# A change to a kernel

A Trainium2 kernel in raw Bass. Each change is traced through the code before it is run; then its result is given, and at the end why.

## The inputs

The reference program's inputs, by name, type and shape:

~~~text
L0_attn_x: float32 [16, 512, 128]
L0_attn_Wq: float32 [1024, 128]
L0_attn_Wk: float32 [256, 128]
L0_attn_Wv: float32 [256, 128]
L0_attn_Wo: float32 [128, 1024]
L0_attn_qA: float32 [8, 128]
L0_attn_qB: float32 [1024, 8]
L0_attn_kA: float32 [8, 128]
L0_attn_kB: float32 [256, 8]
L0_attn_vA: float32 [8, 128]
L0_attn_vB: float32 [256, 8]
L0_attn_oA: float32 [8, 1024]
L0_attn_oB: float32 [128, 8]
L0_ffn_router_w: float32 [128, 64]
L0_ffn_router_b: float32 [64]
L0_ffn_w1: float32 [64, 128, 32]
L0_ffn_b1: float32 [64, 32]
L0_ffn_w2: float32 [64, 32, 128]
L0_ffn_b2: float32 [64, 128]
L0_ffn_sw1: float32 [2, 128, 256]
L0_ffn_sb1: float32 [2, 256]
L0_ffn_sw2: float32 [2, 256, 128]
L0_ffn_sb2: float32 [2, 128]
~~~

## The kernel

This version passes the check below. Parts that the changes do not touch are left out, as marked.

~~~python
from contextlib import ExitStack
import concourse.bass as bass
from concourse import mybir
F32 = mybir.dt.float32
F32R = mybir.dt.float32r
ALU = mybir.AluOpType
ACT = mybir.ActivationFunctionType
AX_X = mybir.AxisListType.X
P = 128
NQ, NKV, HD, RANK = 16, 4, 64, 8
HALF = HD // 2
NE, EH, TOPK = 64, 32, 8
ES, HS = 2, 256
EPS = 1e-5
LORA_SCALE = 16 / RANK
QK_SCALE = HD ** -0.5
class Batch:
    def __init__(self, const, reg=None):
        self.const, self.reg = const, reg
        self.parity = const % 2
    def plus(self, n):
        return Batch(self.const + n, self.reg)
    def index(self):
        return self.const if self.reg is None else self.reg * 2 + self.const
    def nth(self, per_batch, k):
        base = self.const * per_batch + k
        return base if self.reg is None else self.reg * (2 * per_batch) + base
    def has(self, per_batch, k):
        return self.const * per_batch + k > 0
def layer_program(nc, ctx, args, x1_dram, out):
    (x, Wq, Wk, Wv, Wo, qA, qB, kA, kB, vA, vB, oA, oB, router_w, router_b,
     w1, b1, w2, b2, sw1, sb1, sw2, sb2, cos_t, sin_t, ident_d, sel_d, sel_m_d, one_hot_d, low_rows_d, spread_d) = args
    NB, S, D = x.shape
    TT = S // P
    PAIRS = NQ // 2
    GP = PAIRS // NKV
    PERIODS = PAIRS * TT // 2
    AHEAD = 5
    ALL = NB * PERIODS
    QKV = (NQ + 2 * NKV) * HD
    OCH = QKV // P
    PROJ = TT * (QKV // 512)
    EC = NE * EH // P
    EPC = P // EH
    SC = ES * HS // P
    CHUNKS = EC + SC
    LEAD = 4
    RING = LEAD + 1
    assert D == P and S == 512 and NB % 2 == 0 and NB >= 4 and CHUNKS % RING == 0
    assert (2 * (NB - 1)) % 3 == 0 and PERIODS == 16
    def sb(name, shape, dt=F32):
        return ctx.enter_context(nc.sbuf_tensor(name, shape, dt))
    def psum(name):
        return ctx.enter_context(nc.psum_tensor(name, [P, 512], F32))
    def sem(name):
        return ctx.enter_context(nc.semaphore(name))
    def next_tensor():
        return (nc.sbuf_base + 31) // 32 * 32
# ... lines 59 to 69 left out
    wqkv_hi = sb("wqkv_hi", [P, QKV], F32R)
    wqkv_lo = sb("wqkv_lo", [P, QKV], F32R)
    at_work = next_tensor()
    xt_hi = sb("xt_hi", [P, S], F32R)
    xt_lo = sb("xt_lo", [P, S], F32R)
# ... lines 75 to 82 left out
    O_RING = PAIRS + 2
    o_t = sb("o_t", [P, O_RING, S])
    wo_hi = sb("wo_hi", [P, PAIRS, D], F32R)
    wo_lo = sb("wo_lo", [P, PAIRS, D], F32R)
    o_hi = sb("o_hi", [P, 2, S], F32R)
    o_lo = sb("o_lo", [P, 2, S], F32R)
# ... lines 89 to 108 left out
    def over(start, *tensors):
        placed = []
        for name, shape, dt in tensors:
            placed.append(nc.alloc_sbuf_tensor_at(name, shape, dt, offset=start))
            size = 4
            for n in shape[1:]:
                size *= n
            start += size
        return placed
# ... lines 118 to 178 left out
    ps_pair = [ctx.enter_context(nc.psum_tensor(f"ps_pair{i}", [P, 2, 512], F32)) for i in range(2)]
    ps_out = psum("ps_out")
    ps_prep = psum("ps_prep")
    ps_post = psum("ps_post")
# ... lines 183 to 199 left out
    max_done = sem("max_done")
    max_turned = sem("max_turned")
    max_ready = sem("max_ready")
    pv_done = sem("pv_done")
    add_done = sem("add_done")
    half_added = sem("half_added")
    sums_done = sem("sums_done")
    o_copied = sem("o_copied")
    x_loaded = sem("x_loaded")
    prep_pe = sem("prep_pe")
    prep_free = sem("prep_free")
    prep_dve = sem("prep_dve")
    prep_stat = sem("prep_stat")
    prep_rstd = sem("prep_rstd")
    prep_chain = sem("prep_chain")
    post_chain = sem("post_chain")
    xt_hi_done = sem("xt_hi_done")
    roped = sem("roped")
    rope_sum = sem("rope_sum")
    stacked_hi = sem("stacked_hi")
    stacked = sem("stacked")
    spread_done = sem("spread_done")
    y_turned = sem("y_turned")
    inv_done = sem("inv_done")
    inv_hi_done = sem("inv_hi_done")
    inv_lo_done = sem("inv_lo_done")
    scaled = sem("scaled")
    o_high = sem("o_high")
    o_low = sem("o_low")
    projected = sem("projected")
    y_copied = sem("y_copied")
    post_stat = sem("post_stat")
    post_rstd = sem("post_rstd")
    x_again_loaded = sem("x_again_loaded")
    post_dve = sem("post_dve")
    x1_done = sem("x1_done")
    x1_stored = sem("x1_stored")
    loaded_small = sem("loaded_small")
    loaded_w1 = sem("loaded_w1")
    loaded_w2 = sem("loaded_w2")
    loaded_spread = sem("loaded_spread")
    set_pe2 = sem("set_pe2")
    set_act2 = sem("set_act2")
    set_dve2 = sem("set_dve2")
    xe_loaded = sem("xe_loaded")
    norm_dve = sem("norm_dve")
    norm_stat = sem("norm_stat")
    norm_rstd = sem("norm_rstd")
    norm_chain = sem("norm_chain")
    ye_chain = sem("ye_chain")
    prep_pe2 = sem("prep_pe2")
    xe_copied = sem("xe_copied")
    split_dve = sem("split_dve")
    route_dve = sem("route_dve")
    route_exp = sem("route_exp")
    weight_ready = sem("weight_ready")
    up_done = sem("up_done")
    activated = sem("activated")
    weighted = sem("weighted")
    gated_hi_done = sem("gated_hi_done")
    gated_lo_done = sem("gated_lo_done")
# ... lines 261 to 269 left out
    def step(s):
        t = s // 2 % PERIODS
        return t // 2, 2 * (t % 2) + s % 2
    def q_of(b, pair, part):
        return q_block[(2 * b + pair // 4) % 3][:, part, pair % 4, :]
    def tile_and_columns(n):
        return (n, 2) if n < TT else ((n - TT) % TT, (n - TT) // TT)
    PROJ_AT = [r for r in range(PERIODS - 1) if r % 4 != 3]
    TURN_AT = [((r + 1, 3), (r + 2, 2), (r + 1, 3))[r % 4] for r in PROJ_AT[:-1]] + [(PERIODS, 3)]
# ... lines 279 to 281 left out
        if n + 1 < PROJ:
            first_jobs.append(("proj", n + 1))
        first_jobs.append(("turn", n))
    prep_jobs = {(4 * g - 2, 3): ("max", g, 0) for g in range(1, ALL // 4)}
    for c in range(1, NB):
        first = (c - 1) * PERIODS
        prep_jobs[first - 1, 3] = ("x", c, 0)
        for n in range(PROJ):
            prep_jobs[first + PROJ_AT[n], 1] = ("proj", c, n)
            prep_jobs[first + TURN_AT[n][0], TURN_AT[n][1]] = ("turn", c, n)
    prep_order = sorted(prep_jobs)
    assert len(prep_order) == ALL // 4 - 1 + (NB - 1) * (1 + 2 * PROJ)
    counted = [(0,) + job for job in first_jobs] + [(c, kind, n) for kind, c, n in (prep_jobs[at] for at in prep_order) if kind != "max"]
    position = {job: k for k, job in enumerate(counted)}
    def prepared(c, job):
        return position[(c,) + job] + 1
    def job_at(t, side):
        return prep_jobs.get((t, side), (None, 0, 0))
    def prep_bank(c, job):
        if c == 0 and job[0] == "proj":
            return half_bank[job[1] % 3]
        if c == 0 and job[0] == "turn":
            return (half_bank[3], ps_sum[:])[job[1] % 2]
        return ps_prep[:]
    X_STATS, X_NORM = 13, 14
    INV_HI = 1
    SPREAD = 2
    O_SPLIT = 5
    O_PROJ = 6
    Y_COPY, Y_NORMED = 14, 15
    def spread_at(r, side):
        pair = 2 * (r - SPREAD) + (side == 4)
        return pair if 0 <= pair < PAIRS else None
    def spread_bank(pair, alone):
        return half_bank[pair % 4] if alone else ps_post[:]
    def lora_of(o):
        return 0 if o < 8 else 1 if o < 10 else 2
    ROUTER_AT = {"stats": -8, "out": -6, "turn": -4, "split": -3, "logits": -2, "shift": -1, "exp": 0, "probs": 1,
                 "top": 2, "match": 3, "pick": 4, "weigh": 5, "low": 6, "turn_weights": 9, "copy": 10}
    ROUTER_FIRST = {"stats": 0, "out": 2, "turn": 4, "split": 5, "logits": 5, "shift": 6, "exp": 7, "probs": 8,
                    "top": 9, "match": 10, "pick": 11, "weigh": 12, "low": 13, "turn_weights": 14, "copy": 14}
    Y_TURN, Y_STATS, Y_NORM, Y_SUM = 2, 7, 9, 11
    ROUTE_PE = 3
    ROUTE = 11
    A_BIAS, A_BIAS_SPLIT, A_W1_SPLIT, A_SPREAD_COPY, A_W2_SPLIT = 1, 2, 3, 8, 9
    A_STATS, A_NORM, A_TURN, A_LOGITS, A_SHIFT, A_PICK, A_TURN_W = 10, 11, 12, 12, 13, 14, 15
    PIECES = CHUNKS * P // 512
    SET_DVE = 4 + 4 * PIECES
    x_tiles = x.rearrange("b (t p) d -> p (b t) d", p=P)
    x1_tiles = x1_dram.rearrange("b (t p) d -> p (b t) d", p=P)
    out_tiles = out.rearrange("b (t p) d -> p (b t) d", p=P)
    block = ctx.enter_context(nc.Block())
    def slots(slot):
        for n in range(NB):
            slot(Batch(n), left=NB - 1 - n, first=n == 0)
    def routed(b, c, stage):
        at = ROUTER_AT[stage]
        if b.const == 0 and c == ROUTER_FIRST[stage]:
            return Batch(1)
        if at < 0 and c == at + CHUNKS and b.const + 2 < NB:
            return b.plus(2)
        if at >= 0 and c == at and b.const > 0 and b.const + 1 < NB:
            return b.plus(1)
        return None
    @block.sync
    def _(sp):
# ... lines 348 to 366 left out
        def load_x(c):
            sp.wait_ge(prep_dve, c.nth(1, 0))
            sp.dma_start(x_in[:], x_tiles[:, bass.ds(c.index() * TT, TT), :]).then_inc(x_loaded, 16)
        def store_x1(a):
            sp.wait_ge(x1_done, a.nth(1, 1))
            sp.dma_start(x1_tiles[:, bass.ds(a.index() * TT, TT), :], x1).then_inc(x1_stored, 16)
        def load_x_again(a):
            if a.has(1, 0):
                sp.wait_ge(x1_done, a.nth(1, 0))
            sp.dma_start(x_again[:], x_tiles[:, bass.ds(a.index() * TT, TT), :]).then_inc(x_again_loaded, 16)
        def load_x1(c):
            sp.wait_ge(norm_dve, c.nth(1, 0))
            sp.dma_start(x_in[:], x1_tiles[:, bass.ds(c.index() * TT, TT), :]).then_inc(xe_loaded, 16)
        def load_again(a):
            if a.has(1, 0):
                sp.wait_ge(out_done, a.nth(1, 0))
            sp.dma_start(xe_again[:], x1_tiles[:, bass.ds(a.index() * TT, TT), :]).then_inc(xe_again_loaded, 16)
        def store(a):
            sp.wait_ge(out_done, a.nth(1, 1))
            sp.dma_start(out_tiles[:, bass.ds(a.index() * TT, TT), :], out_sb[:]).then_inc(out_stored, 16)
        def load_experts():
            sp.wait_ge(stacked, PROJ * NB)
            sp.dma_start(w1_sb[:, 0:EC * P].rearrange("d (e h) -> d e h", e=NE), w1.rearrange("e d h -> d e h")).then_inc(loaded_w1, 16)
            sp.dma_start(w1_sb[:, EC * P:CHUNKS * P].rearrange("d (e h) -> d e h", e=ES), sw1.rearrange("e d h -> d e h")).then_inc(loaded_w1, 16)
            sp.dma_start(w2_sb[:, 0:EC * D].rearrange("p (c d) -> p c d", d=D), w2.rearrange("(c e) h d -> (e h) c d", e=EPC)).then_inc(loaded_w2, 16)
            sp.dma_start(w2_sb[:, EC * D:CHUNKS * D].rearrange("p (c d) -> p c d", d=D), sw2.rearrange("e (c h) d -> h (e c) d", h=P)).then_inc(loaded_w2, 16)
        def load_spread():
            sp.wait_ge(pv_done, ALL - PERIODS)
            sp.dma_start(spread_raw[:], spread_d).then_inc(loaded_spread, 16)
        def load_first_x1():
            sp.wait_ge(x1_stored, 16)
            sp.wait_ge(set_dve2, 4 + 2 * PIECES)
            sp.dma_start(x_in[:], x1_tiles[:, 0:TT, :]).then_inc(xe_loaded, 16)
        def slot(b, left=0, first=False):
            if left >= 2:
                load_x(b.plus(2))
            if not left:
                load_experts()
                load_spread()
                load_first_x1()
            if not first:
                load_x_again(b.plus(-1))
                store_x1(b.plus(-1))
        def experts_slot(b, left=0, first=False):
            if left >= 2:
                load_x1(b.plus(2))
            if not first:
                load_again(b.plus(-1))
                store(b.plus(-1))
# ... lines 416 to 428 left out
    def _(pool):
# ... lines 430 to 432 left out
        def rstd_of(which, b, stat, done, chain, chain_value):
            pool.wait_ge(stat, b.nth(1, 1))
            nc.gpsimd.tensor_tensor(rstd[:, which, :], mean_var[:, which, :, 1], eps[:], ALU.add).then_inc(chain, 1)
            pool.wait_ge(chain, chain_value)
            nc.gpsimd.tensor_tensor(rstd[:, which, :], rstd[:, which, :], minus_half[:], ALU.pow).then_inc(done, 1)
# ... lines 438 to 450 left out
        def add_probs(t):
# ... lines 452 to 457 left out
            if t % 2 == 0:
                nc.gpsimd.tensor_tensor(total, probs[:, at, :, :], probs[:, at + 1, :, :], ALU.add).then_inc(add_done, 1)
            else:
                pool.wait_ge(exp_done, 2 * t + 1)
                pool.wait_ge(add_done, t)
                nc.gpsimd.tensor_tensor(total, total, probs[:, at, :, :], ALU.add).then_inc(half_added, 1)
                pool.wait_ge(exp_done, 2 * t + 2)
                pool.wait_ge(half_added, t // 2 + 1)
                nc.gpsimd.tensor_tensor(total, total, probs[:, at + 1, :, :], ALU.add).then_inc(add_done, 1)
        def out_low(a, pair):
            n = a * PAIRS + pair
            pool.wait_ge(o_high, n + 1)
            if n >= 2:
                pool.wait_ge(projected, n - 1)
            nc.gpsimd.tensor_tensor(o_lo[:, n % 2, :], o_t[:, n % O_RING, :], o_hi[:, n % 2, :].bitcast(F32),
                                    ALU.subtract).then_inc(o_low, 1)
        def gate_lo(b, c):
            pool.wait_ge(gated_hi_done, b.nth(CHUNKS, c + 1))
            if b.has(CHUNKS, c + 1 - RING):
                pool.wait_ge(down_done, b.nth(CHUNKS, c + 1 - RING))
            nc.gpsimd.tensor_tensor(gated_lo[:, c % RING, :], gated[:, c % RING, :], gated_hi[:, c % RING, :].bitcast(F32),
                                    ALU.subtract).then_inc(gated_lo_done, 1)
        def slot(b):
            for r in range(PERIODS):
# ... lines 482 to 492 left out
                if kind == "proj":
                    rotate(c, n)
        def experts_slot(b, left=0, first=False):
            for c in range(CHUNKS):
                if c + LEAD < CHUNKS:
                    gate_lo(b, c + LEAD)
                elif left:
                    gate_lo(b.plus(1), c + LEAD - CHUNKS)
                n = routed(b, c, "stats")
                if n:
                    rstd_of(2, n, norm_stat, norm_rstd, norm_chain, n.const + 1)
                if not first and c == Y_STATS:
                    rstd_of(3, b.plus(-1), post_stat2, post_rstd2, ye_chain, b.const)
# ... lines 506 to 512 left out
        for pair in range(PAIRS):
# ... lines 514 to 520 left out
    def _(act):
        def x_hi(c):
            act.wait_ge(prep_pe, prepared(c, ("x", 0)))
            nc.scalar.activation(xt_hi[:], ps_prep[:], ACT.Copy).then_inc(xt_hi_done, 1)
        def stack_hi(c, n):
            tt, col = tile_and_columns(n)
            cols = slice(tt * P, tt * P + P)
            act.wait_ge(prep_pe, prepared(c, ("turn", n)))
            bank = prep_bank(c, ("turn", n))
            if col < 2:
# ... lines 531 to 536 left out
            if c >= 2 and tt == 0:
                act.wait_ge(st_done, 2 * (c - 1) * PERIODS)
            nc.scalar.activation(k_pair[c % 2][:, :, 0, cols], bank.rearrange("p (h t) -> p h t", h=NKV), ACT.Copy).then_inc(stacked_hi, 1)
        def exp(s):
            act.wait_ge(st_done, s + 1)
            t = s // 2
            if s % 2 == 0 and t >= 2:
                act.wait_ge(pv_done, t - 1)
                act.wait_ge(add_done, t - 1)
            nc.scalar.activation(probs[:, s % 4, :, :], ps_pair[s % 2][:], ACT.Exp).then_inc(exp_done, 1)
        def copy_max(g):
            act.wait_ge(max_turned, g + 1)
            nc.scalar.activation(max_rows[:, g % 2, :], ps_prep[:], ACT.Copy).then_inc(max_ready, 1)
        def copy_out(n):
            act.wait_ge(pv_done, 2 * n + 2)
            if n >= O_RING:
                act.wait_ge(o_low, n + 1 - O_RING)
            nc.scalar.activation(o_t[:, n % O_RING, :], ps_out[:], ACT.Copy).then_inc(o_copied, 1)
        def inverse_hi(a):
            act.wait_ge(inv_done, a + 1)
            nc.scalar.activation(inv_hi[:], inv_sum[:], ACT.Copy).then_inc(inv_hi_done, 1)
        def out_hi(a, pair):
            n = a * PAIRS + pair
            act.wait_ge(scaled, n + 1)
            if n >= 2:
                act.wait_ge(projected, n - 1)
            nc.scalar.activation(o_hi[:, n % 2, :], o_t[:, n % O_RING, :], ACT.Copy).then_inc(o_high, 1)
        def copy_y(a):
            act.wait_ge(projected, (a + 1) * PAIRS)
            if a > 0:
                act.wait_ge(x1_stored, 16 * a)
            nc.scalar.activation(y_t[:], ps_post[:], ACT.Copy).then_inc(y_copied, 1)
        def copy_xe(c):
            act.wait_ge(prep_pe2, c.nth(ROUTE_PE, 1))
            if c.has(2, 0):
                act.wait_ge(split_dve, c.nth(2, 0))
            nc.scalar.activation(xe_t[:], ps_prep[:], ACT.Copy).then_inc(xe_copied, 1)
        def activate(b, c):
            act.wait_ge(up_done, b.nth(CHUNKS, c + 1))
            if c < EC:
                if b.has(EC, max(c + 1 - RING, 0)):
                    act.wait_ge(weighted, b.nth(EC, max(c + 1 - RING, 0)))
                dst = hidden
            else:
                act.wait_ge(gated_lo_done, b.nth(CHUNKS, c + 1 - RING))
                dst = gated
            nc.scalar.activation(dst[:, c % RING, :], ps_hidden[c % 2], ACT.Silu, bias=bias_cols[:, c:c + 1]).then_inc(activated, 1)
        def gate_hi(b, c):
            if c < EC:
                act.wait_ge(weighted, b.nth(EC, c + 1))
            else:
                act.wait_ge(activated, b.nth(CHUNKS, c + 1))
            if b.has(CHUNKS, c + 1 - RING):
                act.wait_ge(down_done, b.nth(CHUNKS, c + 1 - RING))
            nc.scalar.activation(gated_hi[:, c % RING, :], gated[:, c % RING, :], ACT.Copy).then_inc(gated_hi_done, 1)
        def exponentials(c):
            act.wait_ge(route_dve, c.nth(ROUTE, 3))
            nc.scalar.activation(expo[:], logits[:], ACT.Exp).then_inc(route_exp, 1)
        def copy_ye(b):
            act.wait_ge(down_done, b.nth(CHUNKS, CHUNKS))
            if b.has(1, 0):
                act.wait_ge(post_pe2, b.nth(1, 0))
            nc.scalar.activation(ye_t[:], ps_y[b.parity][:], ACT.Identity, bias=sb2_sum[:, 0:1]).then_inc(ye_copied, 1)
        def slot(b):
            last = b == NB - 1
            for r in range(PERIODS):
# ... lines 603 to 628 left out
                if t % 2 == 0 and t > 0:
                    copy_out(t // 2 - 1)
        def experts_slot(b, left=0, first=False):
            for c in range(CHUNKS):
                if c + LEAD < CHUNKS:
# ... lines 634 to 670 left out
        for n in range(PROJ):
            if n == 1:
                act.wait_ge(set_pe, 5)
                nc.scalar.activation(wo_fold[:, 0, :], ps_out[:], ACT.Copy)
                nc.scalar.activation(wo_fold[:, 1, :], ps_post[:], ACT.Copy).then_inc(set_act, 1)
            stack_hi(0, n)
        copy_max(0)
# ... lines 678 to 682 left out
        for pair in range(PAIRS):
# ... lines 684 to 694 left out
    def _(dve):
        def variance(which, src, stat):
            for t in range(TT):
                nc.vector.bn_stats(stats[:, which, t, :], src[:, t, :])
            dve.drain()
            for t in range(TT):
                last = nc.vector.bn_aggr(mean_var[:, which, t, :], stats[:, which, t, :])
            last.then_inc(stat, 1)
        def normalise(which, out, src, t):
            return nc.vector.tensor_scalar(out[:, t, :], src[:, t, :], mean_var[:, which, t, 0:1], rstd[:, which, t:t + 1],
                                           ALU.subtract, ALU.mult)
        def norm_x(c):
            dve.wait_ge(x_loaded, c.nth(16, 16))
            variance(0, x_in, prep_stat)
        def norm_x_out(c):
            dve.wait_ge(prep_rstd, c + 1)
            if c > 0:
                dve.wait_ge(prep_pe, prepared(c - 1, ("x", 0)))
            for t in range(TT):
                last = normalise(0, x_norm, x_in, t)
            last.then_inc(prep_dve, 1)
        def x_lo(c):
            dve.wait_ge(xt_hi_done, c + 1)
            nc.vector.tensor_tensor(xt_lo[:], ps_prep[:], xt_hi[:].bitcast(F32), ALU.subtract).then_inc(prep_free, 1)
        def rope_products(c, n):
            (tt, col), r = tile_and_columns(n), n % 2
            dve.wait_ge(prep_pe, prepared(c, ("proj", n)))
            width = 512 if col < 2 else NKV * HD
            bank = prep_bank(c, ("proj", n))
            src = bank[:, 0:width].rearrange("p (h i) -> p h i", i=HALF)
            cs = cos_sb[:, tt, :].unsqueeze(1).to_broadcast([P, width // HALF, HALF])
            sn = sin_sb[:, tt, :].unsqueeze(1).to_broadcast([P, width // HALF, HALF])
            nc.vector.tensor_tensor(rope_c[r][:, 0:width].rearrange("p (h i) -> p h i", i=HALF), src, cs, ALU.mult)
            if col == 2:
                if c >= 2:
                    dve.wait_ge(pv_done, (c - 1) * PERIODS)
                nc.vector.tensor_copy(v_sb[c % 2][:, tt, :], bank[:, width:512])
            dst = rope_s[r][:, 0:512] if col < 2 else rope_c[r][:, width:512]
            nc.vector.tensor_tensor(dst.rearrange("p (h i) -> p h i", i=HALF), src, sn,
                                    ALU.mult).then_inc(roped, 1)
        def stack_lo(c, n):
            tt, col = tile_and_columns(n)
            cols = slice(tt * P, tt * P + P)
            bank = prep_bank(c, ("turn", n))
            dve.wait_ge(stacked_hi, c * PROJ + n + 1)
            if col < 2:
                q = q_block[(2 * c + col) % 3]
                nc.vector.tensor_tensor(q[:, 1, :, cols], bank.rearrange("p (h t) -> p h t", h=4), q[:, 0, :, cols].bitcast(F32),
                                        ALU.subtract).then_inc(stacked, 1)
                return
            heads = k_pair[c % 2][:, :, :, cols]
            nc.vector.tensor_tensor(heads[:, :, 1, :], bank.rearrange("p (h t) -> p h t", h=NKV), heads[:, :, 0, :].bitcast(F32),
                                    ALU.subtract).then_inc(stacked, 1)
        def maxima(u):
            c, i = u // 2, u % 2
            group, pair, qt = c // 4, c % PERIODS // 2, 2 * (c % 2) + i
            dve.wait_ge(s_done, u + 1)
            if c % 4 == 0 and i == 0 and group >= 2:
                dve.wait_ge(max_turned, group - 1)
            nc.vector.reduce_max(neg_max[:, group % 2, qt, pair % GP:P:HD], ps_pair[i][:], AX_X, negate=True).then_inc(max_done, 1)
        def inverse(a):
            dve.wait_ge(sums_done, (a + 1) * PAIRS)
            nc.vector.reciprocal(inv_sum[:], ps_sum[:, 0:S // 2]).then_inc(inv_done, 1)
        def inverse_lo(a):
            dve.wait_ge(inv_hi_done, a + 1)
            nc.vector.scalar_tensor_tensor(inv_split[:], inv_hi[:].bitcast(F32), low_rows[:, 0:1], inv_sum[:],
                                           ALU.mult, ALU.add).then_inc(inv_lo_done, 1)
        def scale_out(a, pair, alone=False):
            n = a * PAIRS + pair
            dve.wait_ge(spread_done, n + 1)
            dve.wait_ge(o_copied, n + 1)
            nc.vector.tensor_tensor(o_t[:, n % O_RING, :], o_t[:, n % O_RING, :], spread_bank(pair, alone), ALU.mult).then_inc(scaled, 1)
        def y_stats(a):
            dve.wait_ge(y_turned, a + 1)
            variance(1, ps_post[:].rearrange("p (t d) -> p t d", t=TT), post_stat)
        def y_norm(a):
            dve.wait_ge(post_rstd, a + 1)
            for t in range(TT):
                last = normalise(1, x1, ps_post[:].rearrange("p (t d) -> p t d", t=TT), t)
            last.then_inc(post_dve, 1)
        def residual(a):
            dve.wait_ge(post_dve, a + 1)
            dve.wait_ge(x_again_loaded, 16 * (a + 1))
            nc.vector.tensor_tensor(x1, x1, x_again[:], ALU.add).then_inc(x1_done, 1)
        def norm_xe(c):
            dve.wait_ge(xe_loaded, c.nth(16, 16))
            variance(2, x_in, norm_stat)
        def norm_xe_out(c):
            dve.wait_ge(norm_rstd, c.nth(1, 1))
            if c.has(ROUTE_PE, 1 - ROUTE_PE):
                dve.wait_ge(prep_pe2, c.nth(ROUTE_PE, 1 - ROUTE_PE))
            for t in range(TT):
                last = normalise(2, x_norm, x_in, t)
            last.then_inc(norm_dve, 1)
        def split_x(c):
            dve.wait_ge(xe_copied, c.nth(1, 1))
            if c.has(CHUNKS, -CHUNKS):
                dve.wait_ge(up_done, c.nth(CHUNKS, -CHUNKS))
            nc.vector.tensor_copy(xe_hi[c.parity][:], xe_t[:]).then_inc(split_dve, 1)
            dve.wait_ge(split_dve, c.nth(2, 1))
            nc.vector.tensor_tensor(xe_lo[c.parity][:], xe_t[:], xe_hi[c.parity][:].bitcast(F32), ALU.subtract).then_inc(split_dve, 1)
        def per_token(k):
            return small[:, k, :].unsqueeze(2).to_broadcast([P, TT, NE])
        def shift_logits(c):
            dve.wait_ge(prep_pe2, c.nth(ROUTE_PE, 2))
            bias = router_bias[:].unsqueeze(1).to_broadcast([P, TT, NE])
            nc.vector.tensor_tensor(logits[:], ps_prep[:, 0:TT * NE].rearrange("p (t e) -> p t e", t=TT), bias, ALU.add).then_inc(route_dve, 1)
            dve.wait_ge(route_dve, c.nth(ROUTE, 1))
            nc.vector.reduce_max(small[:, 0, :], logits[:], AX_X, negate=True).then_inc(route_dve, 1)
            dve.wait_ge(route_dve, c.nth(ROUTE, 2))
            nc.vector.tensor_tensor(logits[:], logits[:], per_token(0), ALU.add).then_inc(route_dve, 1)
        def probabilities(c):
            dve.wait_ge(route_exp, c.nth(1, 1))
            nc.vector.reduce_sum(small[:, 1, :], expo[:], AX_X).then_inc(route_dve, 1)
            dve.wait_ge(route_dve, c.nth(ROUTE, 4))
            nc.vector.reciprocal(small[:, 2, :], small[:, 1, :]).then_inc(route_dve, 1)
            dve.wait_ge(route_dve, c.nth(ROUTE, 5))
            nc.vector.tensor_tensor(expo[:], expo[:], per_token(2), ALU.mult).then_inc(route_dve, 1)
        def top(c):
            dve.drain()
            for t in range(TT):
                last = nc.vector.max(top8[:, t, :], expo[:, t, :])
            last.then_inc(route_dve, 1)
        def match(c):
            dve.wait_ge(route_dve, c.nth(ROUTE, 7))
            nc.vector.reduce_sum(small[:, 3, :], top8[:], AX_X)
            for t in range(TT):
                last = nc.vector.match_replace(chosen[:, t, :], top8[:, t, :], expo[:, t, :], -1.0)
            last.then_inc(route_dve, 1)
        def pick(c):
            dve.wait_ge(route_dve, c.nth(ROUTE, 8))
            nc.vector.scalar_tensor_tensor(weights[:], chosen[:], 0.0, expo[:], ALU.is_lt, ALU.mult)
            nc.vector.reciprocal(small[:, 4, :], small[:, 3, :]).then_inc(route_dve, 1)
        def weigh(c):
            dve.wait_ge(route_dve, c.nth(ROUTE, 9))
            nc.vector.tensor_tensor(weights[:], weights[:], per_token(4), ALU.mult).then_inc(route_dve, 1)
            dve.wait_ge(route_dve, c.nth(ROUTE, 10))
            if c.has(ROUTE_PE, 0):
                dve.wait_ge(prep_pe2, c.nth(ROUTE_PE, 0))
            nc.vector.tensor_copy(weight_split[:, :, 0, :].bitcast(F32R), weights[:]).then_inc(weight_ready, 1)
        def weigh_lo(c):
            dve.wait_ge(weight_ready, c.nth(2, 1))
            nc.vector.tensor_tensor(weight_split[:, :, 1, :], weights[:], weight_split[:, :, 0, :], ALU.subtract).then_inc(weight_ready, 1)
        def copy_weights(c):
            dve.wait_ge(prep_pe2, c.nth(ROUTE_PE, 3))
            if c.has(CHUNKS, -CHUNKS):
                dve.wait_ge(down_done, c.nth(CHUNKS, -CHUNKS))
            nc.vector.tensor_copy(weight_t[c.parity][:], ps_prep[:]).then_inc(route_dve, 1)
        def weigh_hidden(b, c):
            dve.wait_ge(activated, b.nth(CHUNKS, c + 1))
            if b.has(CHUNKS, c + 1 - RING):
                dve.wait_ge(gated_lo_done, b.nth(CHUNKS, c + 1 - RING))
            nc.vector.tensor_tensor(gated[:, c % RING, :], hidden[:, c % RING, :], ps_weight[c % 3], ALU.mult).then_inc(weighted, 1)
        def ye_stats(a):
            dve.wait_ge(post_pe2, a.nth(1, 1))
            variance(3, ps_y[a.parity][:].rearrange("p (t d) -> p t d", t=TT), post_stat2)
        def ye_norm(a):
            dve.wait_ge(post_rstd2, a.nth(1, 1))
            if a.has(16, 0):
                dve.wait_ge(out_stored, a.nth(16, 0))
            for t in range(TT):
                last = normalise(3, out_sb, ps_y[a.parity][:].rearrange("p (t d) -> p t d", t=TT), t)
            last.then_inc(post_dve2, 1)
        def ye_sum(a):
            dve.wait_ge(post_dve2, a.nth(1, 1))
            dve.wait_ge(xe_again_loaded, a.nth(16, 16))
            nc.vector.tensor_tensor(out_sb[:], out_sb[:], xe_again[:], ALU.add).then_inc(out_done, 1)
        ROUTER = [("stats", norm_xe), ("out", norm_xe_out), ("split", split_x), ("shift", shift_logits), ("probs", probabilities),
                  ("top", top), ("match", match), ("pick", pick), ("weigh", weigh), ("low", weigh_lo), ("copy", copy_weights)]
        def split_weights(raw, hi, lo, loaded, piece, done_before):
            if piece == 0:
                dve.wait_ge(loaded, 32)
            cols = slice(512 * piece, 512 * piece + 512)
            nc.vector.tensor_copy(hi[:, cols], raw[:, cols]).then_inc(set_dve2, 1)
            dve.wait_ge(set_dve2, done_before + 2 * piece + 1)
            nc.vector.tensor_tensor(lo[:, cols], raw[:, cols], hi[:, cols].bitcast(F32), ALU.subtract).then_inc(set_dve2, 1)
        def ahead(r):
            if r == A_BIAS_SPLIT:
                dve.wait_ge(loaded_small, 7 * 16)
                dve.wait_ge(set_act2, 1)
                nc.vector.tensor_tensor(sb2_sum[:], bias_cols[:, CHUNKS:CHUNKS + 1], bias_cols[:, CHUNKS + 1:CHUNKS + 2], ALU.add).then_inc(set_dve2, 1)
                nc.vector.tensor_copy(b2_hi[:], b2_sb[:]).then_inc(set_dve2, 1)
                dve.wait_ge(set_dve2, 2)
                nc.vector.tensor_tensor(b2_lo[:], b2_sb[:], b2_hi[:].bitcast(F32), ALU.subtract).then_inc(set_dve2, 1)
            if A_W1_SPLIT <= r < A_W1_SPLIT + PIECES:
                split_weights(w1_sb, w1_hi, w1_lo, loaded_w1, r - A_W1_SPLIT, 3)
            if r == A_SPREAD_COPY:
                dve.wait_ge(loaded_spread, 16)
                dve.wait_ge(st_done, 2 * (ALL - PERIODS // 2))
                nc.vector.tensor_copy(spread[:], spread_raw[:]).then_inc(set_dve2, 1)
            if A_W2_SPLIT <= r < A_W2_SPLIT + PIECES:
                split_weights(w2_sb, w2_hi, w2_lo, loaded_w2, r - A_W2_SPLIT, 4 + 2 * PIECES)
            if r == A_STATS:
                norm_xe(Batch(0))
            if r == A_NORM:
                norm_xe_out(Batch(0))
            if r == A_TURN:
                split_x(Batch(0))
            if r == A_SHIFT:
                probabilities(Batch(0))
            if r == A_PICK:
                top(Batch(0))
                match(Batch(0))
                pick(Batch(0))
                weigh(Batch(0))
                weigh_lo(Batch(0))
            if r == A_TURN_W:
                copy_weights(Batch(0))
        def slot(b):
            last = b == NB - 1
            for r in range(PERIODS):
                t = b * PERIODS + r
                if b > 0 and spread_at(r - 1, 4) is not None:
                    scale_out(b - 1, spread_at(r - 1, 4))
                kind, c, n = job_at(t - 1, 3)
                if kind == "turn":
                    stack_lo(c, n)
                if kind == "x" and t > 0:
                    x_lo(c)
                if r == Y_NORMED and b > 0:
                    y_stats(b - 1)
                if last and r == A_SHIFT:
                    shift_logits(Batch(0))
                if b > 0 and spread_at(r, 1) is not None:
                    scale_out(b - 1, spread_at(r, 1))
                kind, c, n = job_at(t, 1)
                if kind == "proj":
                    rope_products(c, n)
                if t + AHEAD < ALL:
                    maxima(2 * (t + AHEAD))
                    maxima(2 * (t + AHEAD) + 1)
                kind, c, n = job_at(t, 2)
                if kind == "turn":
                    stack_lo(c, n)
                if b > 0 and r == 0:
                    inverse(b - 1)
                if b > 0 and r == INV_HI:
                    inverse_lo(b - 1)
                if r == X_STATS and b + 2 < NB:
                    norm_x(Batch(b + 2))
                if r == X_NORM and b + 2 < NB:
                    norm_x_out(b + 2)
                if r == Y_NORMED and b > 0:
                    y_norm(b - 1)
                    residual(b - 1)
                if last:
                    ahead(r)
        def experts_slot(b, left=0, first=False):
            for c in range(CHUNKS):
                if c + LEAD < EC:
                    weigh_hidden(b, c + LEAD)
                elif left and c + LEAD >= CHUNKS:
                    weigh_hidden(b.plus(1), c + LEAD - CHUNKS)
                for name, stage in ROUTER:
                    n = routed(b, c, name)
                    if n:
                        stage(n)
                if not first and c == Y_STATS:
                    ye_stats(b.plus(-1))
                if not first and c == Y_NORM:
                    ye_norm(b.plus(-1))
                if not first and c == Y_SUM:
# ... lines 957 to 964 left out
        for n in range(3):
            cols = slice(512 * n, 512 * n + 512)
            dve.wait_ge(set_act, 2 + n)
            nc.vector.tensor_copy(wqkv_hi[:, cols], w_fold[:, n, :]).then_inc(set_dve, 1)
            dve.wait_ge(set_dve, 2 + 2 * n)
            nc.vector.tensor_tensor(wqkv_lo[:, cols], w_fold[:, n, :], wqkv_hi[:, cols].bitcast(F32), ALU.subtract).then_inc(set_dve, 1)
        norm_x(Batch(1))
        for n in range(PROJ + 2):
# ... lines 973 to 976 left out
        dve.wait_ge(set_act, 5)
        nc.vector.tensor_copy(wo_hi[:].rearrange("p (a c) d -> p a (c d)", a=2), wo_fold).then_inc(set_dve, 1)
        dve.wait_ge(set_dve, 8)
        nc.vector.tensor_tensor(wo_lo[:].rearrange("p (a c) d -> p a (c d)", a=2), wo_fold,
                                wo_hi[:].rearrange("p (a c) d -> p a (c d)", a=2).bitcast(F32), ALU.subtract).then_inc(set_dve, 1)
        norm_x_out(1)
        for u in range(2 * AHEAD):
# ... lines 984 to 989 left out
        for pair in range(PAIRS):
# ... lines 991 to 1001 left out
    def _(pe):
        mm, turn = nc.tensor.matmul, nc.tensor.transpose
        def turn_x(c):
            pe.wait_ge(prep_dve, c + 1)
            for t in range(TT):
                last = turn(ps_prep[:, t * P:(t + 1) * P], x_norm[:, t, :], ident[:])
            last.then_inc(prep_pe, 1)
        def wait_first_free(job):
            kind, n = job
            if kind == "proj" and n == 0:
                pe.wait_ge(prep_free, 1)
            if kind == "proj" and n >= 3:
                pe.wait_ge(roped, n - 2)
            if kind == "turn" and n >= 2:
                pe.wait_ge(stacked, n - 1)
        def wait_prep_free(t, side):
            k = prep_order.index((t, side))
            if k == 0:
                pe.wait_ge(stacked, PROJ)
                return
            wait_prep_read(prep_jobs[prep_order[k - 1]])
        def wait_prep_read(job):
            kind, c, n = job
            if kind == "x":
                pe.wait_ge(prep_free, c + 1)
            if kind == "max":
                pe.wait_ge(max_ready, c + 1)
            if kind == "proj":
                pe.wait_ge(roped, c * PROJ + n + 1)
            if kind == "turn":
                pe.wait_ge(stacked, c * PROJ + n + 1)
        def do_job(c, job):
# ... lines 1034 to 1038 left out
            if job[0] == "proj":
                rows, cols = slice(tt * P, tt * P + P), slice(col * 512, col * 512 + 512)
                mm(bank, xt_hi[:, rows], wqkv_hi[:, cols], start=True, stop=False)
                mm(bank, xt_hi[:, rows], wqkv_lo[:, cols], start=False, stop=False)
                mm(bank, xt_lo[:, rows], wqkv_hi[:, cols], start=False, stop=True).then_inc(prep_pe, 1)
            else:
                pe.wait_ge(rope_sum, c * PROJ + n + 1)
                src = (rope_c if col < 2 else rope_s)[n % 2]
                for h in range(4):
                    last = turn(bank[:, h * P:(h + 1) * P], src[:, h * P:(h + 1) * P], ident[:])
                last.then_inc(prep_pe, 1)
        def scores(u, ahead=True):
            c, i = u // 2, u % 2
            b, pair, qt = c // PERIODS, c % PERIODS // 2, 2 * (c % 2) + i
            if pair % (PAIRS // 2) == 0:
                pe.wait_ge(stacked, b * PROJ + TT + (TT if pair else 0) + qt + 1)
            if ahead:
                pe.wait_ge(exp_done, u - 2 * AHEAD + 1)
            elif c > 0:
                pe.wait_ge(max_done, u - 1)
            q, k = q_of(b, pair, 0), k_pair[b % 2]
            for j in range(2):
                rows = slice(j * HD, j * HD + HD)
                last = mm(ps_pair[i][:, j, :], q[rows, qt * P:(qt + 1) * P], k[rows, pair // GP, 0, :], start=True, stop=True)
            last.then_inc(s_done, 1)
        def turn_max(g):
            pe.wait_ge(max_done, 8 * (g + 1))
            for qt in range(TT):
                last = turn(ps_prep[:, qt * P:(qt + 1) * P], neg_max[:, g % 2, qt, :], ident[:])
            last.then_inc(max_turned, 1)
# ... lines 1069 to 1089 left out
        def attend(t):
            b = t // PERIODS
            pe.wait_ge(exp_done, 2 * t + 2)
            if t % 2 == 0 and t > 0:
                pe.wait_ge(o_copied, t // 2)
            for s in (2 * t, 2 * t + 1):
                pair, kt = step(s)
                for j in range(2):
                    kv = pair // GP
                    last = mm(ps_out[HD * j:HD * j + HD, :], v_sb[b % 2][:, kt, kv * HD:(kv + 1) * HD], probs[:, s % 4, j, :],
                              start=(kt == 0), stop=(kt == TT - 1))
            last.then_inc(pv_done, 1)
        def row_sums(n):
            b, pair = n // PAIRS, n % PAIRS
            pe.wait_ge(add_done, 2 * n + 2)
            if pair == 0 and b > 0:
                pe.wait_ge(inv_done, b)
            for j in range(2):
                for half in range(2):
                    g = 32 * (2 * j + half)
                    last = mm(ps_sum[g:g + 32, 0:S // 2], one_hot[:, pair, :], probs_sum[:, n % 2, j, half * (S // 2):(half + 1) * (S // 2)],
                              start=(pair == 0), stop=(pair == PAIRS - 1))
            last.then_inc(sums_done, 1)
        def spread_inverse(a, pair, alone=False):
            if pair == 0:
                pe.wait_ge(inv_lo_done, a + 1)
                if not alone and a > 0:
                    pe.wait_ge(post_dve, a)
            elif not alone:
                pe.wait_ge(scaled, a * PAIRS + pair)
            elif pair >= 4:
                pe.wait_ge(scaled, a * PAIRS + pair - 3)
            bank = spread_bank(pair, alone)
            for half in range(2):
                last = mm(bank[:, half * (S // 2):(half + 1) * (S // 2)], sel[:, pair, half, :], inv_split[:], start=True, stop=True)
            last.then_inc(spread_done, 1)
        def project(a, pair, alone=False):
            n = a * PAIRS + pair
            if pair == 0 and not alone:
                pe.wait_ge(scaled, a * PAIRS + PAIRS)
            if pair == 0 and alone:
                pe.wait_ge(post_dve, a)
            pe.wait_ge(o_low, n + 1)
            mm(ps_post[:], wo_hi[:, pair, :], o_hi[:, n % 2, :], start=(pair == 0), stop=False)
            mm(ps_post[:], wo_lo[:, pair, :], o_hi[:, n % 2, :], start=False, stop=False)
            mm(ps_post[:], wo_hi[:, pair, :], o_lo[:, n % 2, :], start=False, stop=(pair == PAIRS - 1)).then_inc(projected, 1)
        def turn_y(a):
            pe.wait_ge(y_copied, a + 1)
            for t in range(TT):
                last = turn(ps_post[:, t * P:(t + 1) * P], y_t[:, t * P:(t + 1) * P], ident[:])
            last.then_inc(y_turned, 1)
        def turn_xe(c):
            pe.wait_ge(norm_dve, c.nth(1, 1))
            if c.has(ROUTE, 0):
                pe.wait_ge(route_dve, c.nth(ROUTE, 0))
            for t in range(TT):
                last = turn(ps_prep[:, t * P:(t + 1) * P], x_norm[:, t, :], ident[:])
            last.then_inc(prep_pe2, 1)
        def make_logits(c):
            pe.wait_ge(xe_copied, c.nth(1, 1))
            for t in range(TT):
                last = mm(ps_prep[:, t * NE:(t + 1) * NE], xe_t[:, t * P:(t + 1) * P], router_sb[:], start=True, stop=True)
            last.then_inc(prep_pe2, 1)
        def turn_weights(c):
            pe.wait_ge(weight_ready, c.nth(2, 2))
            for t in range(TT):
                last = turn(ps_prep[:, t * P:(t + 1) * P], weight_split[:, t, :, :].rearrange("p a e -> p (a e)"), ident[:])
            last.then_inc(prep_pe2, 1)
        def up(b, c):
            if c == 0:
                pe.wait_ge(split_dve, b.nth(2, 2))
                pe.wait_ge(route_dve, b.nth(ROUTE, ROUTE))
            if b.has(CHUNKS, c - 1):
                pe.wait_ge(activated, b.nth(CHUNKS, c - 1))
            if c < EC:
                if b.has(EC, max(c - 2, 0)):
                    pe.wait_ge(weighted, b.nth(EC, max(c - 2, 0)))
# ... lines 1167 to 1170 left out
            mm(out, w1_hi[:, cols], xe_lo[b.parity][:], start=False, stop=False)
            mm(out, w1_lo[:, cols], xe_hi[b.parity][:], start=False, stop=True).then_inc(up_done, 1)
        def down(b, c):
            out = ps_y[b.parity][:]
# ... lines 1175 to 1184 left out
            pe.wait_ge(gated_lo_done, b.nth(CHUNKS, c + 1))
            mm(out, w2_hi[:, c * D:(c + 1) * D], gated_lo[:, c % RING, :], start=False, stop=(c == CHUNKS - 1)).then_inc(down_done, 1)
        def turn_ye(a):
            pe.wait_ge(ye_copied, a.nth(1, 1))
            for t in range(TT):
                last = turn(ps_y[a.parity][:, t * P:(t + 1) * P], ye_t[:, t * P:(t + 1) * P], ident[:])
            last.then_inc(post_pe2, 1)
        def prepare(t, side):
            kind, c, n = job_at(t, side)
            if kind is None:
                return
            wait_prep_free(t, side)
            if kind == "max":
                turn_max(c)
            else:
                do_job(c, (kind, n))
        def ahead(r, side):
            if side == 1 and r == A_BIAS:
                pe.wait_ge(loaded_small, 7 * 16)
                pe.wait_ge(stacked, PROJ * NB)
                turn(ps_prep[:, 0:CHUNKS + ES], bias_rows[:], ident[0:CHUNKS + ES, 0:CHUNKS + ES]).then_inc(set_pe2, 1)
            if side == 1 and r == A_BIAS + 1:
                pe.wait_ge(set_act2, 1)
            if side == 1 and r == A_TURN:
                pe.wait_ge(max_ready, 4 * NB)
                turn_xe(Batch(0))
            if side == 2 and r == A_LOGITS:
                make_logits(Batch(0))
            if side == 1 and r == A_TURN_W:
                turn_weights(Batch(0))
        def slot(b):
            for r in range(PERIODS):
                t = b * PERIODS + r
                scores_t(2 * t)
                scores_t(2 * t + 1)
                if b > 0 and spread_at(r, 1) is not None:
                    spread_inverse(b - 1, spread_at(r, 1))
                if b == NB - 1:
                    ahead(r, 1)
                prepare(t, 1)
                if b > 0 and O_PROJ <= r < O_PROJ + PAIRS:
                    project(b - 1, r - O_PROJ)
                if t + AHEAD < ALL:
                    scores(2 * (t + AHEAD))
                    scores(2 * (t + AHEAD) + 1)
                prepare(t, 2)
                if t > 0:
                    attend(t - 1)
                if t % 2 == 0 and t > 0:
                    row_sums(t // 2 - 1)
                prepare(t, 3)
                if b > 0 and r == Y_COPY:
                    turn_y(b - 1)
                if b > 0 and spread_at(r, 4) is not None:
                    spread_inverse(b - 1, spread_at(r, 4))
                if b == NB - 1:
                    ahead(r, 2)
        def experts_slot(b, left=0, first=False):
            for c in range(CHUNKS):
                down(b, c)
                if c + LEAD < CHUNKS:
                    up(b, c + LEAD)
                elif left:
                    up(b.plus(1), c + LEAD - CHUNKS)
                n = routed(b, c, "turn")
                if n:
                    turn_xe(n)
                n = routed(b, c, "logits")
                if n:
                    make_logits(n)
                n = routed(b, c, "turn_weights")
                if n:
                    turn_weights(n)
                if not first and c == Y_TURN:
                    turn_ye(b.plus(-1))
        pe.wait_ge(ident_loaded, 16)
# ... lines 1261 to 1296 left out
        for pair in range(PAIRS + 3):
# ... lines 1298 to 1308 left out
def layer_kernel(nc, x, Wq, Wk, Wv, Wo, qA, qB, kA, kB, vA, vB, oA, oB, router_w, router_b,
                 w1, b1, w2, b2, sw1, sb1, sw2, sb2, cos_t, sin_t, ident_d, sel_d, sel_m_d, one_hot_d, low_rows_d, spread_d, out):
    x1_dram = nc.dram_tensor("x_after_attention", x.shape, F32, kind="Internal").ap()
    with ExitStack() as ctx:
        layer_program(nc, ctx, (x, Wq, Wk, Wv, Wo, qA, qB, kA, kB, vA, vB, oA, oB, router_w, router_b,
                                w1, b1, w2, b2, sw1, sb1, sw2, sb2, cos_t, sin_t, ident_d, sel_d, sel_m_d, one_hot_d, low_rows_d,
                                spread_d), x1_dram, out)
_INS = ['L0_attn_x', 'L0_attn_Wq', 'L0_attn_Wk', 'L0_attn_Wv', 'L0_attn_Wo', 'L0_attn_qA', 'L0_attn_qB', 'L0_attn_kA',
# ... lines 1317 to 1322 left out
    def tiled(a):
        return np.ascontiguousarray(a.astype(np.float32).reshape(seq // P, P, HALF).transpose(1, 0, 2))
    pairs, row = NQ // 2, np.arange(P)
# ... lines 1326 to 1341 left out
def kernel(**inputs):
# ... lines 1343 to 1350 left out
    args = [nc.dram_tensor(name, a.shape, _mybir.dt.from_np(a.dtype), kind="ExternalInput").ap()
            for name, a in arrays.items()]
    args.append(nc.dram_tensor("out_0_dram", shape, _mybir.dt.float32, kind="ExternalOutput").ap())
# ... lines 1354 to 1357 left out
~~~

## The check

Each version is built for the chip and then run in the instruction-level simulator with its race detector on. The run must end, and the outputs must be finite and agree with the reference within bounds. A version can fail by a data race, a semaphore race, a deadlock, NaN or inf, wrong values, a read of memory that it has not written, or a refusal by the build. The simulator fills memory that was never written with NaN and refuses most reads of bytes that still belong to an earlier tile.

## Change 1, to the kernel above

~~~diff
--- before.py
+++ after.py
@@ -227,6 +227,7 @@
     o_high = sem("o_high")
     o_low = sem("o_low")
     projected = sem("projected")
+    half_projected = sem("half_projected")
     y_copied = sem("y_copied")
     post_stat = sem("post_stat")
     post_rstd = sem("post_rstd")
@@ -309,6 +310,9 @@
     O_SPLIT = 5
     O_PROJ = 6
     Y_COPY, Y_NORMED = 14, 15
+    BOTH = [r for r in PROJ_AT if O_PROJ <= r < O_PROJ + PAIRS]
+    def joint(b, r):
+        return 0 < b < NB - 1 and r in BOTH
     def spread_at(r, side):
         pair = 2 * (r - SPREAD) + (side == 4)
         return pair if 0 <= pair < PAIRS else None
@@ -918,11 +922,13 @@
                 if b > 0 and spread_at(r, 1) is not None:
                     scale_out(b - 1, spread_at(r, 1))
                 kind, c, n = job_at(t, 1)
-                if kind == "proj":
+                if kind == "proj" and not joint(b, r):
                     rope_products(c, n)
                 if t + AHEAD < ALL:
                     maxima(2 * (t + AHEAD))
                     maxima(2 * (t + AHEAD) + 1)
+                if joint(b, r):
+                    rope_products(c, n)
                 kind, c, n = job_at(t, 2)
                 if kind == "turn":
                     stack_lo(c, n)
@@ -1133,6 +1139,37 @@
             mm(ps_post[:], wo_hi[:, pair, :], o_hi[:, n % 2, :], start=(pair == 0), stop=False)
             mm(ps_post[:], wo_lo[:, pair, :], o_hi[:, n % 2, :], start=False, stop=False)
             mm(ps_post[:], wo_hi[:, pair, :], o_lo[:, n % 2, :], start=False, stop=(pair == PAIRS - 1)).then_inc(projected, 1)
+        def project_halves(t, second):
+            kind, c, n = job_at(t, 1)
+            a, r = t // PERIODS - 1, t % PERIODS
+            pair = r - O_PROJ
+            at = a * PAIRS + pair
+            (tt, col), bank = tile_and_columns(n), prep_bank(c, (kind, n))
+            tokens, cols = slice(tt * P, tt * P + P), slice(col * 512, col * 512 + 512)
+            rows_in, rows_out = slice(0, HD), slice(HD, P)
+            if second:
+                rows_in, rows_out = rows_out, rows_in
+                pe.wait_ge(half_projected, 2 * (a * len(BOTH) + BOTH.index(r) + 1))
+            else:
+                wait_prep_free(t, 1)
+                if pair == 0:
+                    pe.wait_ge(scaled, at + PAIRS)
+                else:
+                    pe.wait_ge(projected, at)
+                pe.wait_ge(o_low, at + 1)
+            inward = [(xt_hi, wqkv_hi), (xt_hi, wqkv_lo), (xt_lo, wqkv_hi)]
+            outward = [(wo_hi, o_hi), (wo_lo, o_hi), (wo_hi, o_lo)]
+            for term, ((xt, w), (wo, o)) in enumerate(zip(inward, outward)):
+                begin, end = not second and term == 0, second and term == 2
+                last_in = mm(bank, xt[rows_in, tokens], w[rows_in, cols], start=begin, stop=end)
+                last_out = mm(ps_post[:], wo[rows_out, pair, :], o[rows_out, at % 2, :], start=begin and pair == 0,
+                              stop=end and pair == PAIRS - 1)
+            if second:
+                last_in.then_inc(prep_pe, 1)
+                last_out.then_inc(projected, 1)
+            else:
+                last_in.then_inc(half_projected, 1)
+                last_out.then_inc(half_projected, 1)
         def turn_y(a):
             pe.wait_ge(y_copied, a + 1)
             for t in range(TT):
@@ -1221,12 +1258,17 @@
                     spread_inverse(b - 1, spread_at(r, 1))
                 if b == NB - 1:
                     ahead(r, 1)
-                prepare(t, 1)
-                if b > 0 and O_PROJ <= r < O_PROJ + PAIRS:
-                    project(b - 1, r - O_PROJ)
+                if joint(b, r):
+                    project_halves(t, False)
+                else:
+                    prepare(t, 1)
+                    if b > 0 and O_PROJ <= r < O_PROJ + PAIRS:
+                        project(b - 1, r - O_PROJ)
                 if t + AHEAD < ALL:
                     scores(2 * (t + AHEAD))
                     scores(2 * (t + AHEAD) + 1)
+                if joint(b, r):
+                    project_halves(t, True)
                 prepare(t, 2)
                 if t > 0:
                     attend(t - 1)
~~~

### Trace

1. Diff, hunk by hunk.
- A new semaphore `half_projected`.
- `BOTH` and `joint(b, r)` select periods.
- DVE `slot`: in joint periods `rope_products` moves behind the two `maxima` calls.
- PE `project_halves(t, second)`: K=64 halves of a "proj" job into `ps_prep` and of `project` into `ps_post`. Semaphores: `prep_pe`, `projected`, `half_projected`, `scaled`, `o_low`.
- PE `slot`: the first half replaces `prepare(t, 1)` and `project`; the second half comes after `scores`.

2. Constants. TT=4 and QKV=1536, so PROJ=12. `PROJ_AT` = 0,1,2,4,5,6,8,9,10,12,13,14. PAIRS=8 and O_PROJ=6 give `BOTH` = 6,8,9,10,12,13. Periods 7 and 11 keep the plain `project` (pairs 1 and 5) and have no "proj" job. `joint` holds for b = 1..NB-2. `prep_jobs[first + PROJ_AT[n], 1]` with first=(c-1)*16 gives c=b+1 ≤ NB-1, so a "proj" job exists in every joint period. The last slot, which has no such job, is excluded. Turns sit on sides 2 and 3 and maxima turns on side 3, so nothing overwrites a side-1 key. In DVE `slot`, `kind, c, n` from `job_at(t, 1)` are still unchanged when the moved call uses them, because `maxima` assigns only its own locals.

3. Operands. Inward first: `xt[0:64, tokens]`, `w[0:64, cols]`; second: 64:128 of both. Outward is the reverse: `wo[64:128, pair, :]` with `o[64:128, at % 2, :]`, then 0:64. Stationary and moving operands start on the same partition, 0 or 64, each with 128 stationary columns and 512 outputs in one bank. `scores` already uses F32R operands at `rows` 0 and 64. All source tensors are F32R. Legal.

4. Arithmetic. Do three terms times two halves give the same sum? inward: hi·hi, hi·lo, lo·hi over K 0:64, then 64:128. outward: the terms of `project` over both halves. `begin` is true only for term 0 of the first phase, and for `ps_post` only with pair 0; `end` only for term 2 of the second. Both phases write all 128 partitions and 512 columns of their bank, so the written bits set in phase one let phase two add. Does a start fall in either bank between phases? Only `scores` is issued between, into `ps_pair`. `spread_at` gives pairs only for r=2..5, so `spread_inverse` does not touch `ps_post` from r=6 on. Sums intact.

5. Row tiles. The Trainium skill's PSUM page says two TensorE writes from different row tiles into one bank and quadrant collide. Within a phase, rows 0:64 go to `ps_prep` and 64:128 to `ps_post`: different banks. Between phases each bank changes row tile. `pe.wait_ge(half_projected, 2 * (...))` needs both first-phase last matmuls. Values: b=1, r=6: 2; r=8: 4; r=13: 12; b=2, r=6: a=1 gives 14. Each joint period adds exactly 2, and no later first phase precedes the wait. The awaited count cannot be met early or by other increments. Both banks close here.

6. Entry into phase one. `ps_prep`: `wait_prep_free(t, 1)` waits for the reader of the previous job: (6,1) after turn (5,3), (8,1) after turn (7,3), (9,1) after proj (8,1), (10,1) after (9,3), (12,1) after (11,3), (13,1) after (12,1). Those reads imply the earlier writes completed. `ps_post`: pair 0 waits `scaled, at + PAIRS`, which covers all eight spreads and their reads; other pairs wait `projected, at`, covering the previous project whole, for example half 0:64 at r=8 before half 64:128 at r=9.

7. Exit from phase two. Next user of `ps_prep` waits `roped` or later, and `roped` follows `prep_pe` from `last_in`. Next user of `ps_post` at r=7 and r=11 is the plain `project`, with only `pe.wait_ge(o_low, n + 1)`. Can that full-height matmul meet the 0:64 half still running? `out_low(n)` waits `projected, n - 1`, which does not cover the immediately previous pair. Between them stand `prepare(6, 3)` (the maxima turn, whose `wait_prep_free` requires `roped` of the period's job, hence `last_in` done), `attend`, and `scores_t`. `last_out` is issued just after `last_in`, so it is not covered by that wait itself. The full matmul takes row groups 0:64 too, so it is not a disjoint row tile of the same tiling mode; the TensorE page says matmuls start and end in program order, and the measured collision is of different row tiles of one mode. The skill does not state the mixed case. Several long matmuls lie between, so overlap in time is hardly possible; a strict detector remains a small risk.

8. Deadlock by the moved order. PE in a joint period: first half, `scores` (`s_done`), second half (`prep_pe`). DVE: `maxima` (`s_done`), then `rope_products` (`prep_pe`). The orders match. `scores` waits `exp_done, u - 2*AHEAD + 1` = 2t+1, fed by `scores_t(2t)` issued earlier in the period. `stack_lo` for side 2 still follows rope on DVE, and `prepare(t, 2)` follows the second half on PE.

9. New dependency: the "proj" result now also needs `o_low(at + 1)` and `scaled`. At r=6, `scale_out(b - 1, 7)` is at the top of the DVE period, before maxima and rope, and its spread was issued at r=5 side 4. `o_low`: Pool must do `out_low` for this pair before the `rotate` of period r. Pool's and ACT's `slot` are partly left out; O_SPLIT=5 against O_PROJ=6 places the split a period ahead, and the printed `rotate` ends Pool's loop body. `out_low(n)` waits only `projected, n - 1`, the project two periods before its use. In that placement no cycle forms: the split of pair r-6 comes from period r-1, whose needs reach back to period r-2.

10. Buffer reuse. `out_hi` and `out_low` overwrite `o_hi`/`o_lo` slot n%2 after `projected, n - 1`, that is after project n-2. For a joint project that increment sits on second-phase `last_out`, and the first phase was awaited before. `rope_c[n % 2]` is overwritten after `prep_pe` for proj n, behind turn n-2: proj 7 at r=9 follows turn 5 at (7,3); proj 8 at r=10 follows turn 6 at (9,3). The order of `prep_pe` increments is unchanged, so `prepared()` stays valid. `xt_hi` is replaced only after the next "x" turn, behind proj 11 at r=14, which is not joint.

11. Does moving rope delay break `ps_pair`? `maxima` runs earlier relative to rope, not later, so `max_done` is only sooner. The new semaphore adds one to the printed set.

12. Weighing. No certain fault appears. The riskiest new access is the row-tile change in `ps_prep` and `ps_post` between phases, closed by the `half_projected` wait. Remaining risks: the full-after-half write to `ps_post` at r=7 and r=11 without a wait (a possible B), then the hidden Pool order (a possible D). The forecast is a pass.

Verdict before the run: it passes the check (chance of passing: 80 in 100).

### Result

The version passed the check. It also gave the right result on a Trainium2 chip.

## Why change 1 passed

A near version failed with a data race:

~~~text
PsumBankConflict: PSUM bank conflict (core 0): PE WRITE(ps_prep) and the earlier PE WRITE(ps_prep) both use PSUM bank 5, partitions 0-31, and nothing orders them: the earlier instruction is PE instruction #909 and engine PE is only synchronized with PE instructions through #888. PSUM collision: two Tensor Engine matmuls from different row tiles (stationary operands at SBUF partitions 0 and 64, tiling mode 64x128) write the same PSUM bank quadrant (partitions 0-127 and 0-127) without ordering. The PE array runs different row tiles of one tiling mode concurrently; on trn2 this is NRT error 1004 (PSUM_COLLISION) at 4 or more fp32 columns per matmul and silently wrong sums at 1-2 columns.
[cut]
~~~

From that version to this one:

~~~diff
--- before.py
+++ after.py
@@ -228,4 +228,5 @@
     o_low = sem("o_low")
     projected = sem("projected")
+    half_projected = sem("half_projected")
     y_copied = sem("y_copied")
     post_stat = sem("post_stat")
@@ -310,4 +311,7 @@
     O_PROJ = 6
     Y_COPY, Y_NORMED = 14, 15
+    BOTH = [r for r in PROJ_AT if O_PROJ <= r < O_PROJ + PAIRS]
+    def joint(b, r):
+        return 0 < b < NB - 1 and r in BOTH
     def spread_at(r, side):
         pair = 2 * (r - SPREAD) + (side == 4)
@@ -919,9 +923,11 @@
                     scale_out(b - 1, spread_at(r, 1))
                 kind, c, n = job_at(t, 1)
-                if kind == "proj":
+                if kind == "proj" and not joint(b, r):
                     rope_products(c, n)
                 if t + AHEAD < ALL:
                     maxima(2 * (t + AHEAD))
                     maxima(2 * (t + AHEAD) + 1)
+                if joint(b, r):
+                    rope_products(c, n)
                 kind, c, n = job_at(t, 2)
                 if kind == "turn":
@@ -1134,26 +1140,35 @@
             mm(ps_post[:], wo_lo[:, pair, :], o_hi[:, n % 2, :], start=False, stop=False)
             mm(ps_post[:], wo_hi[:, pair, :], o_lo[:, n % 2, :], start=False, stop=(pair == PAIRS - 1)).then_inc(projected, 1)
-        def project_both(t, a, pair):
+        def project_halves(t, second):
             kind, c, n = job_at(t, 1)
+            a, r = t // PERIODS - 1, t % PERIODS
+            pair = r - O_PROJ
             at = a * PAIRS + pair
             (tt, col), bank = tile_and_columns(n), prep_bank(c, (kind, n))
             tokens, cols = slice(tt * P, tt * P + P), slice(col * 512, col * 512 + 512)
-            top, bottom = slice(0, HD), slice(HD, P)
-            wait_prep_free(t, 1)
-            if pair == 0:
-                pe.wait_ge(scaled, at + PAIRS)
-            pe.wait_ge(o_low, at + 1)
+            rows_in, rows_out = slice(0, HD), slice(HD, P)
+            if second:
+                rows_in, rows_out = rows_out, rows_in
+                pe.wait_ge(half_projected, 2 * (a * len(BOTH) + BOTH.index(r) + 1))
+            else:
+                wait_prep_free(t, 1)
+                if pair == 0:
+                    pe.wait_ge(scaled, at + PAIRS)
+                else:
+                    pe.wait_ge(projected, at)
+                pe.wait_ge(o_low, at + 1)
             inward = [(xt_hi, wqkv_hi), (xt_hi, wqkv_lo), (xt_lo, wqkv_hi)]
             outward = [(wo_hi, o_hi), (wo_lo, o_hi), (wo_hi, o_lo)]
-            for turn_no, (rows_in, rows_out) in enumerate(((top, bottom), (bottom, top))):
-                for term in range(3):
-                    xt, w = inward[term]
-                    wo, o = outward[term]
-                    first, end = turn_no == 0 and term == 0, turn_no == 1 and term == 2
-                    last_in = mm(bank, xt[rows_in, tokens], w[rows_in, cols], start=first, stop=end)
-                    last_out = mm(ps_post[:], wo[rows_out, pair, :], o[rows_out, at % 2, :], start=first and pair == 0,
-                                  stop=end and pair == PAIRS - 1)
-            last_in.then_inc(prep_pe, 1)
-            last_out.then_inc(projected, 1)
+            for term, ((xt, w), (wo, o)) in enumerate(zip(inward, outward)):
+                begin, end = not second and term == 0, second and term == 2
+                last_in = mm(bank, xt[rows_in, tokens], w[rows_in, cols], start=begin, stop=end)
+                last_out = mm(ps_post[:], wo[rows_out, pair, :], o[rows_out, at % 2, :], start=begin and pair == 0,
+                              stop=end and pair == PAIRS - 1)
+            if second:
+                last_in.then_inc(prep_pe, 1)
+                last_out.then_inc(projected, 1)
+            else:
+                last_in.then_inc(half_projected, 1)
+                last_out.then_inc(half_projected, 1)
         def turn_y(a):
             pe.wait_ge(y_copied, a + 1)
@@ -1244,14 +1259,15 @@
                 if b == NB - 1:
                     ahead(r, 1)
-                outward = b > 0 and O_PROJ <= r < O_PROJ + PAIRS
-                if outward and job_at(t, 1)[0] == "proj":
-                    project_both(t, b - 1, r - O_PROJ)
+                if joint(b, r):
+                    project_halves(t, False)
                 else:
                     prepare(t, 1)
-                    if outward:
+                    if b > 0 and O_PROJ <= r < O_PROJ + PAIRS:
                         project(b - 1, r - O_PROJ)
                 if t + AHEAD < ALL:
                     scores(2 * (t + AHEAD))
                     scores(2 * (t + AHEAD) + 1)
+                if joint(b, r):
+                    project_halves(t, True)
                 prepare(t, 2)
                 if t > 0:
~~~

The weak place is the change of row tile within one bank. `project_halves(t, False)` writes `ps_prep` from stationary rows 0:64, and `project_halves(t, True)` writes the same bank from rows 64:128. `ps_post` gets the two halves in the opposite order.

The deciding rule is on the PSUM page and in the message: TensorE writes from different row tiles of one tiling mode must not meet unordered in one bank and quadrant. Queue order is not enough.

The near version's `project_both` issued both turns back to back, with increments only on the final `last_in` and `last_out`. The message names two `ps_prep` writes with stationary partitions 0 and 64, mode 64x128, and PE synchronized only through #888 when #909 was the earlier write. The pair is likely the two turns of one call.

Here each first half puts one increment on its last matmul into each bank, and `pe.wait_ge(half_projected, 2 * (a * len(BOTH) + BOTH.index(r) + 1))` takes both: 2, 4, ... 12 in slot 1, then 14. `scores` fills the gap.

Across periods, `pe.wait_ge(projected, at)` orders `ps_post`. The near version had no such wait for pairs after 0; whether that alone fails is not run. `wait_prep_free(t, 1)` does the same for `ps_prep` in both versions. The DVE move matches the PE order: scores before the second half.

The trace in hindsight. The forecast was right. Step 5 decided it: first-phase matmuls use separate banks, and the wait on both increments separates the phases; its values 2, 4, 12 and 14 recount correctly. One slip is in step 9: `out_low(n)` does not wait only on `projected`, since `pool.wait_ge(o_high, n + 1)` stands before that wait; the conclusion is unharmed. Step 7's doubt, a full-height `project` at r=7 or r=11 after a 64-row half in `ps_post`, is settled for the checker, which accepted it; the one correct chip run shows no harm there but gives no general rule. Step 9 rested on left-out Pool and ACT lines in `slot`, and step 8 partly on `scores_t`; the finished run settles that no deadlock arises in this version. Step 3's claim about the dtype of the `scores` operands rested on allocations not printed.

To carry over. When a matmul is split over K into 64-row halves that accumulate in one PSUM bank, check that a PE wait on the first half's completion or an explicit drain stands before the second half. Check too that a wait or an explicit drain orders the next half-height user of that bank after the last one, if it is from a different row tile of the same tiling mode.
